# Deeper software pipeline across experts: whole-bank hidden product, reordered engine steps and earlier row gather

A Trainium2 kernel in raw Bass, reviewed for correctness before it was run.

## The reference

~~~python
import numpy as np
import jax
import jax.numpy as jnp
def _softmax(x, axis=-1):
    return jax.nn.softmax(x, axis=axis)
def _gelu(x):
    return jax.nn.gelu(x, approximate=True)
def _silu(x):
    return jax.nn.silu(x)
def _sigmoid(x):
    return jax.nn.sigmoid(x)
def _layernorm(x, axis=-1, eps=1e-05):
    m = jnp.mean(x, axis=axis, keepdims=True)
    v = jnp.var(x, axis=axis, keepdims=True)
    return (x - m) / jnp.sqrt(v + eps)
def _scatter_add(tgt, idx, src, axis=0):
    return tgt.at[idx].add(src)
def _segment_sum(src, seg, n):
    return jax.ops.segment_sum(src, seg, n)
kernel_name = 'mk_cond_resid_d1_seqx_r4_8e56b4'
def setup_inputs(seed: int=0):
    np.random.seed(seed)
    _w = jnp.asarray
    def _rec_inputs():
        import jax
        import jax.numpy as jnp
        _rk = jax.random.key(seed)
        x = -0.0003929 + 0.9999 * jax.random.normal(jax.random.fold_in(_rk, 1), (4, 512, 256), jnp.float32)
        _lenS = 512 - jax.random.randint(jax.random.fold_in(_rk, 7), (4,), 0, max(1, 512 // 4) + 1, jnp.int32)
        _lenS2 = 512 - jax.random.randint(jax.random.fold_in(_rk, 8), (4,), 0, max(1, 512 // 4) + 1, jnp.int32)
        itok_BxS_2_50255 = jax.random.randint(jax.random.fold_in(_rk, 11), (4, 512), 2, 12564, jnp.int32)
        cond_1024 = -0.00920427 + 1.00102 * jax.random.normal(jax.random.fold_in(_rk, 12), (4, 256), jnp.float32)
        return (x, itok_BxS_2_50255, cond_1024)
    x, itok_BxS_2_50255, cond_1024 = _rec_inputs()
    def _L0_cond_setup():
        import jax, jax.numpy as jnp
        import numpy as np
        HASH_PRIME = 5099
        MIN_CAPACITY = 4
        key = jax.random.key(seed)
        ks = jax.random.split(key, 8)
        B, T, D, F, E = (8, 512, 256, 512, 16)
        return {'x': jax.random.normal(ks[0], (B, T, D), dtype=jnp.float32), 'token_ids': jax.random.randint(ks[1], (B, T), 0, 50257, dtype=jnp.int32), 'shift_state': jax.random.normal(ks[2], (B, D), dtype=jnp.float32), 'time_maa_k': jax.random.uniform(ks[3], (D,), dtype=jnp.float32), 'time_maa_r': jax.random.uniform(ks[4], (D,), dtype=jnp.float32), 'w_recept': jax.random.normal(ks[5], (D, D), dtype=jnp.float32) * 0.02, 'w_key': jax.random.normal(ks[6], (E, D, F), dtype=jnp.float32) * 0.02, 'w_value': jax.random.normal(ks[7], (E, F, D), dtype=jnp.float32) * 0.02}
    _L0_cond_all = _L0_cond_setup()
    _L0_cond_in = {k: v for k, v in _L0_cond_all.items() if k in ('time_maa_k', 'time_maa_r', 'w_recept', 'w_key', 'w_value')}
    del _L0_cond_all
    return {'x': x, 'itok_BxS_2_50255': itok_BxS_2_50255, 'cond_1024': cond_1024, 'L0_cond_time_maa_k': _L0_cond_in['time_maa_k'], 'L0_cond_time_maa_r': _L0_cond_in['time_maa_r'], 'L0_cond_w_recept': _L0_cond_in['w_recept'], 'L0_cond_w_key': _L0_cond_in['w_key'], 'L0_cond_w_value': _L0_cond_in['w_value']}
def reference(x, itok_BxS_2_50255, cond_1024, L0_cond_time_maa_k, L0_cond_time_maa_r, L0_cond_w_recept, L0_cond_w_key, L0_cond_w_value):
    import jax
    import jax.numpy as jnp
    def _L0_cond_ref(x, token_ids, shift_state, time_maa_k, time_maa_r, w_recept, w_key, w_value):
        import jax, jax.numpy as jnp
        import numpy as np
        HASH_PRIME = 5099
        MIN_CAPACITY = 4
        B, T, D = x.shape
        E = w_key.shape[0]
        N = B * T
        C = max(MIN_CAPACITY, N // E)
        xprev = jnp.concatenate([shift_state[:, None, :], x[:, :-1]], axis=1)
        dxprev = xprev - x
        xk = x + dxprev * time_maa_k
        xr = x + dxprev * time_maa_r
        e_idx = token_ids.reshape(N).astype(jnp.int32) * HASH_PRIME % E
        onehot = (e_idx[:, None] == jnp.arange(E, dtype=jnp.int32)[None, :]).astype(jnp.int32)
        pos = jnp.take_along_axis(jnp.cumsum(onehot, axis=0), e_idx[:, None], axis=1)[:, 0] - 1
        keep = pos < C
        slot = jnp.where(keep, e_idx * C + pos, E * C)
        xk_flat = xk.reshape(N, D)
        buf = jnp.zeros((E * C + 1, D), dtype=x.dtype).at[slot].set(xk_flat)
        expert_in = buf[:E * C].reshape(E, C, D)
        h = jnp.square(jax.nn.relu(jnp.einsum('ecd,edf->ecf', expert_in, w_key)))
        expert_out = jnp.einsum('ecf,efd->ecd', h, w_value)
        out_pad = jnp.concatenate([expert_out.reshape(E * C, D), jnp.zeros((1, D), dtype=x.dtype)], axis=0)
        y = out_pad[slot].reshape(B, T, D)
        r = jax.nn.sigmoid(jnp.einsum('btd,ed->bte', xr, w_recept))
        return r * y
    x = x + _L0_cond_ref(x, itok_BxS_2_50255, cond_1024, L0_cond_time_maa_k, L0_cond_time_maa_r, L0_cond_w_recept, L0_cond_w_key, L0_cond_w_value)
    return x
_drawn_inputs = setup_inputs
def setup_inputs(seed=0):
    import zlib
    import numpy as np
    out = dict(_drawn_inputs(seed))
    spreads = {}
    factors = {'cond_1024': 8.0,
     'L0_cond_time_maa_k': 5.961,
     'L0_cond_time_maa_r': 8.0,
     'L0_cond_w_recept': 8.0,
     'L0_cond_w_key': 3.406,
     'L0_cond_w_value': 3.107}
    for name, (base, spread) in spreads.items():
        noise = np.random.default_rng([zlib.crc32(name.encode()), seed]).standard_normal(out[name].shape)
        drawn = base * np.exp(spread * noise) if base else spread * noise
        out[name] = jnp.asarray(drawn.astype(out[name].dtype))
    for name, factor in factors.items():
        out[name] = (out[name] * factor).astype(out[name].dtype)
    return out
~~~

## The kernel before

This version passed the check below.

~~~python
from contextlib import ExitStack
import concourse.bass as bass
from concourse import mybir
P = 128
HASH_PRIME = 5099
ALU = mybir.AluOpType
ACT = mybir.ActivationFunctionType
AX_X = mybir.AxisListType.X
F32 = mybir.dt.float32
F32R = mybir.dt.float32r
BF16 = mybir.dt.bfloat16
I32 = mybir.dt.int32
U32 = mybir.dt.uint32
SLOTS = 4
def build(nc, x, pairs, ids, consts, weights, out):
    B, T, D = x.shape
    N = B * T
    E = weights.shape[0]
    DK = D // P
    F = weights.shape[2] // (2 * DK)
    FK = F // P
    C = N // E
    K = N // P
    assert C == P and DK == 2 and E == 16 and FK == 4 and K == 16
    HALF = FK // 2 * C
    NO_ROW = 2 * N
    ROUNDS = E // SLOTS
    out_rows = out.rearrange("b t d -> (b t) d")
    with ExitStack() as ctx:
        def sb(name, shape, dt=F32):
            return ctx.enter_context(nc.sbuf_tensor(name, shape, dt))
        def psum(name, cols):
            return ctx.enter_context(nc.psum_tensor(name, [P, cols], F32))
        def sem(name):
            return ctx.enter_context(nc.semaphore(name))
        tok = sb("tok", [P, K], I32)
        tok_low = sb("tok_low", [P, K], I32)
        etab3 = sb("etab3", [P, E, K], I32)
        etab = sb("etab", [P, E, K], I32)
        not_first = sb("not_first", [P, E, K], BF16)
        k_plus1 = sb("k_plus1", [P, E, K], BF16)
        p_times_k = sb("p_times_k", [P, 1])
        slot_no = sb("slot_no", [P, C], BF16)
        earlier = sb("earlier", [P, P], BF16)
        ident = sb("ident", [P, P])
        onehot = sb("onehot", [P, E, K], BF16)
        running = sb("running", [P, E, K])
        counts = sb("counts", [P, E], BF16)
        ranked = sb("ranked", [P, E, K])
        ranked_own = sb("ranked_own", [P, E, K])
        rank = sb("rank", [P, K])
        in_slot = sb("in_slot", [P, K, C], BF16)
        base_val = sb("base_val", [P, K, E], BF16)
        k_val = sb("k_val", [P, K, E], BF16)
        empty_far = sb("empty_far", [P, E])
        gather_idx = sb("gather_idx", [P, E], I32)
        scatter_idx = sb("scatter_idx", [P, E], I32)
        cst = sb("cst", [P, DK * D + 2 * DK])
        wt = [sb(f"wt{s}", [P, 2 * DK * F]) for s in range(SLOTS)]
        pair = [sb(f"pair{s}", [P, 2 * D]) for s in range(SLOTS)]
        orow = [sb(f"orow{s}", [P, D]) for s in range(SLOTS)]
        gcur = [sb(f"gcur{s}", [P, 1], I32) for s in range(SLOTS)]
        scur = [sb(f"scur{s}", [P, 1], I32) for s in range(SLOTS)]
        dx = [sb(f"dx{s}", [P, D]) for s in range(2)]
        xT = [sb(f"xT{s}", [P, DK * C]) for s in range(2)]
        xkT = [sb(f"xkT{s}", [P, DK * C]) for s in range(2)]
        xrT = [sb(f"xrT{s}", [P, DK * C]) for s in range(2)]
        relu = sb("relu", [P, 2, HALF])
        hT = sb("hT", [P, 2, HALF])
        w_rT_hi, w_rT_lo = (sb(f"w_rT_{x}", [P, DK * D], F32R) for x in ("hi", "lo"))
        xrT_hi, xrT_lo = ([sb(f"xrT_{x}{s}", [P, DK * C], F32R) for s in range(2)] for x in ("hi", "lo"))
        w2_hi, w2_lo = ([sb(f"w2_{x}{s}", [P, FK * D], F32R) for s in range(2)] for x in ("hi", "lo"))
        hT_hi, hT_lo = (sb(f"hT_{x}", [P, 2, HALF], F32R) for x in ("hi", "lo"))
        gate = [sb(f"gate{s}", [P, D]) for s in range(2)]
        gated = [sb(f"gated{s}", [P, D]) for s in range(2)]
        ps_tr = [psum(f"ps_tr{s}", 2 * DK * C) for s in range(2)]
        ps_h = [psum(f"ps_h{s}", 512) for s in range(2)]
        ps_r = [psum(f"ps_r{s}", 512) for s in range(2)]
        ps_y = [psum(f"ps_y{s}", 512) for s in range(2)]
        ps_base = ps_r[0][:, 0:E]
        ps_list = ps_r[1][:, 0:E]
        w_rT = cst[:, 0:DK * D]
        maa_k = cst[:, DK * D:DK * D + DK]
        maa_r = cst[:, DK * D + DK:DK * D + 2 * DK]
        tok_in = sem("tok_in")
        const_in = sem("const_in")
        out_filled = sem("out_filled")
        tables = sem("tables")
        route = sem("route")
        base_done = sem("base_done")
        slots_ready = sem("slots_ready")
        list_done = sem("list_done")
        w_in = [sem(f"w_in{s}") for s in range(SLOTS)]
        pair_in = [sem(f"pair_in{s}") for s in range(SLOTS)]
        scattered = [sem(f"scattered{s}") for s in range(SLOTS)]
        dx_done = sem("dx_done")
        tr_done = sem("tr_done")
        xT_done = sem("xT_done")
        xk_done = sem("xk_done")
        xr_done = sem("xr_done")
        h_done = sem("h_done")
        relu_done = sem("relu_done")
        sq_done = sem("sq_done")
        hT_hi_done = sem("hT_hi_done")
        hT_lo_done = sem("hT_lo_done")
        w_rT_hi_done = sem("w_rT_hi_done")
        w_rT_lo_done = sem("w_rT_lo_done")
        xr_hi_done = sem("xr_hi_done")
        xr_lo_done = sem("xr_lo_done")
        w2_hi_done = sem("w2_hi_done")
        w2_lo_done = sem("w2_lo_done")
        r_done = sem("r_done")
        gate_done = sem("gate_done")
        y_done = sem("y_done")
        gated_done = sem("gated_done")
        gcur_done = sem("gcur_done")
        added = sem("added")
        R_COUNTS, R_VALUES, R_LISTS = 5, 6, 12
        def rounds(eng, body):
            for u in range(SLOTS):
                body(u, u)
            with eng.Fori(1, ROUNDS - 1) as i:
                loop_round[0] = i
                for u in range(SLOTS):
                    body(i * SLOTS + u, u)
            for u in range(SLOTS):
                body((ROUNDS - 1) * SLOTS + u, u)
        loop_round = [None]
        def round_of(e):
            return e // SLOTS if isinstance(e, int) else loop_round[0]
        def at_least(e, n):
            return e >= n if isinstance(e, int) else True
        def before(e, n):
            return e < n if isinstance(e, int) else True
        def fill(eng, batches):
            for b in batches:
                eng.dma_start(out[b].rearrange("(a t) d -> a (t d)", a=32),
                              x[b].rearrange("(a t) d -> a (t d)", a=32)).then_inc(out_filled, 16)
        block = ctx.enter_context(nc.Block())
        @block.sync
        def _(sp):
            sp.dma_start(tok[:, :], ids.rearrange("(p k) -> p k", k=K)).then_inc(tok_in, 16)
            for e in range(SLOTS):
                if e == 2:
                    sp.wait_ge(pair_in[0], 16)
                    fill(sp, range(1, B))
                sp.dma_start(wt[e][:, :], weights[e]).then_inc(w_in[e], 16)
            with sp.Fori(1, ROUNDS) as i:
                for u in range(SLOTS):
                    sp.wait_ge(hT_lo_done, i * (2 * SLOTS) + 2 * (u - SLOTS + 1))
                    sp.dma_start(wt[u][:, :], weights[bass.ds(i * SLOTS + u, 1)].rearrange("a p n -> (a p) n")
                                 ).then_inc(w_in[u], 16)
        @block.gpsimd
        def _(pool):
            pool.iota(etab3[:, :, :], [[pow(HASH_PRIME, -1, E), E], [0, K]], channel_multiplier=0).then_inc(tables, 1)
            pool.memset(not_first[:, :, :], 1.0).then_inc(tables, 1)
            pool.memset(earlier[:, :], 1.0).then_inc(tables, 1)
            pool.wait_ge(tables, 3)
            pool.memset(not_first[:, :, 0:1], 0.0).then_inc(tables, 1)
            pool.affine_select(out=earlier[:, :], in_=earlier[:, :], compare_op=ALU.is_gt, fill=0.0, base=0,
                               pattern=[[1, P]], channel_multiplier=-1).then_inc(tables, 1)
            pool.iota(p_times_k[:, :], [[0, 1]], channel_multiplier=K,
                      allow_small_or_imprecise_dtypes=True).then_inc(tables, 1)
            pool.iota(k_plus1[:, :, :], [[0, E], [1, K]], base=1, channel_multiplier=0,
                      allow_small_or_imprecise_dtypes=True).then_inc(tables, 1)
            pool.iota(slot_no[:, :], [[1, C]], base=1, channel_multiplier=0,
                      allow_small_or_imprecise_dtypes=True).then_inc(tables, 1)
            pool.memset(ident[:, :], 0.0).then_inc(tables, 1)
            pool.wait_ge(tables, 9)
            pool.affine_select(out=ident[:, :], in_=ident[:, :], compare_op=ALU.not_equal, fill=1.0, base=0,
                               pattern=[[-1, P]], channel_multiplier=1).then_inc(tables, 1)
            last_row = pool.to_reg(N - 1)
            def gather(idx, slot):
                pool.indirect_dma_start(pair[slot][:, :], None, pairs,
                                        bass.IndirectOffsetOnAxis(ap=idx.bitcast(U32), axis=0),
                                        bounds_check=last_row, oob_is_err=False).then_inc(pair_in[slot], 16)
            def difference(e, slot, nth):
                pool.wait_ge(pair_in[slot], nth * 16)
                if at_least(e, 2):
                    pool.wait_ge(tr_done, e - 1)
                pool.tensor_tensor(dx[slot % 2][:, :], pair[slot][:, 0:D], pair[slot][:, D:2 * D],
                                   ALU.subtract).then_inc(dx_done, 1)
            pool.wait_ge(route, R_LISTS)
            for e in range(SLOTS):
                gather(gather_idx[:, e:e + 1], e)
            difference(0, 0, 1)
            difference(1, 1, 1)
            def step(e, u):
                if before(e, E - 2):
                    difference(e + 2, (u + 2) % SLOTS, round_of(e) + (u + 2) // SLOTS + 1)
                pool.wait_ge(gated_done, e + 1)
                if at_least(e, SLOTS):
                    pool.wait_ge(scattered[u], round_of(e) * 16)
                pool.tensor_tensor(orow[u][:, :], pair[u][:, D:2 * D], gated[u % 2][:, :],
                                   ALU.add).then_inc(added, 1)
                pool.wait_ge(out_filled, 16 * B)
                pool.wait_ge(added, e + 1)
                pool.indirect_dma_start(out_rows, bass.IndirectOffsetOnAxis(ap=scur[u][:, :].bitcast(U32), axis=0),
                                        orow[u][:, :], None, bounds_check=last_row,
                                        oob_is_err=False).then_inc(scattered[u], 16)
                if before(e, E - SLOTS):
                    pool.wait_ge(route, R_LISTS)
                    pool.wait_ge(gcur_done, e + 1)
                    gather(gcur[u][:, :], u)
            rounds(pool, step)
            for u in range(SLOTS):
                pool.wait_ge(scattered[u], ROUNDS * 16)
        @block.scalar
        def _(act):
            act.dma_start(cst[:, :], consts).then_inc(const_in, 16)
            fill(act, range(1))
            def copy_xT(e, par):
                act.wait_ge(tr_done, e + 1)
                nc.scalar.activation(xT[par][:, :], ps_tr[par][:, 0:DK * C], ACT.Copy).then_inc(xT_done, 1)
            def round_xr(e, par):
                act.wait_ge(xr_done, e + 1)
                nc.scalar.activation(xrT_hi[par][:, :], xrT[par][:, :], ACT.Copy).then_inc(xr_hi_done, 1)
            def step(e, u):
                par = u % 2
                act.wait_ge(w_in[u], (round_of(e) + 1) * 16)
                if at_least(e, 2):
                    act.wait_ge(y_done, e - 1)
                nc.scalar.activation(w2_hi[par][:, :], wt[u][:, DK * F:2 * DK * F], ACT.Copy).then_inc(w2_hi_done, 1)
                def hidden(h):
                    act.wait_ge(h_done, e * 2 + (h + 1))
                    nc.scalar.activation(relu[:, h, :], ps_h[h][:, 0:HALF], ACT.Relu).then_inc(relu_done, 1)
                    if h == 1 and before(e, E - 1):
                        copy_xT(e + 1, (u + 1) % 2)
                    act.wait_ge(relu_done, e * 2 + (h + 1))
                    nc.scalar.activation(hT[:, h, :], relu[:, h, :], ACT.Square).then_inc(sq_done, 1)
                    act.wait_ge(sq_done, e * 2 + (h + 1))
                    nc.scalar.activation(hT_hi[:, h, :], hT[:, h, :], ACT.Copy).then_inc(hT_hi_done, 1)
                hidden(0)
                hidden(1)
                act.wait_ge(r_done, e + 1)
                nc.scalar.activation(gate[par][:, :], ps_r[par][:, 0:D], ACT.Sigmoid).then_inc(gate_done, 1)
                if before(e, E - 1):
                    round_xr(e + 1, (u + 1) % 2)
            act.wait_ge(const_in, 16)
            nc.scalar.activation(w_rT_hi[:, :], w_rT, ACT.Copy).then_inc(w_rT_hi_done, 1)
            copy_xT(0, 0)
            round_xr(0, 0)
            rounds(act, step)
        @block.vector
        def _(dve):
            n_route = [0]
            def link(ins):
                n_route[0] += 1
                ins.then_inc(route, 1)
            def linked():
                dve.wait_ge(route, n_route[0])
            dve.wait_ge(tables, 10)
            link(nc.vector.tensor_scalar(etab[:, :, :], etab3[:, :, :], E - 1, None, ALU.bitwise_and))
            dve.wait_ge(tok_in, 16)
            link(nc.vector.tensor_scalar(tok_low[:, :], tok[:, :], E - 1, None, ALU.bitwise_and))
            linked()
            link(nc.vector.tensor_tensor(onehot[:, :, :], etab[:, :, :],
                                         tok_low[:, :].rearrange("p (a k) -> p a k", a=1).broadcast_to([P, E, K]),
                                         ALU.is_equal))
            linked()
            link(nc.vector.tensor_tensor_scan(running[:, :, :].rearrange("p e k -> p (e k)"),
                                              not_first[:, :, :].rearrange("p e k -> p (e k)"),
                                              onehot[:, :, :].rearrange("p e k -> p (e k)"),
                                              0.0, ALU.mult, ALU.add))
            linked()
            link(nc.vector.tensor_copy(counts[:, :], running[:, :, K - 1]))
            nc.vector.tensor_scalar(base_val[:, :, :].rearrange("p k e -> p e k"), onehot[:, :, :],
                                    p_times_k[:, 0:1], None, ALU.mult)
            link(nc.vector.tensor_tensor(k_val[:, :, :].rearrange("p k e -> p e k"), onehot[:, :, :],
                                         k_plus1[:, :, :], ALU.mult))
            dve.wait_ge(base_done, 1)
            link(nc.vector.tensor_tensor(ranked[:, :, :], running[:, :, :],
                                         ps_base.rearrange("p (e a) -> p e a", a=1).broadcast_to([P, E, K]), ALU.add))
            linked()
            link(nc.vector.tensor_tensor(ranked_own[:, :, :], ranked[:, :, :], onehot[:, :, :], ALU.mult))
            linked()
            link(nc.vector.reduce_sum(rank[:, :], ranked_own[:, :, :].rearrange("p e k -> p k e"), AX_X))
            linked()
            for k in range(K):
                nc.vector.tensor_scalar(in_slot[:, k, :], slot_no[:, :], rank[:, k:k + 1], None,
                                        ALU.is_equal).then_inc(slots_ready, 1)
            dve.wait_ge(list_done, 1)
            link(nc.vector.tensor_scalar(gather_idx[:, :], ps_list, -1.0, 0.0, ALU.add, ALU.max))
            link(nc.vector.tensor_scalar(empty_far[:, :], ps_list, 0.0, float(NO_ROW), ALU.is_equal, ALU.mult))
            linked()
            link(nc.vector.scalar_tensor_tensor(scatter_idx[:, :], ps_list, -1.0, empty_far[:, :],
                                                ALU.add, ALU.add))
            assert n_route[0] == R_LISTS, n_route
            def lerp(e, par, dst, maa, done):
                dxT = ps_tr[par][:, DK * C:2 * DK * C]
                for k in range(DK):
                    cols = slice(k * C, (k + 1) * C)
                    ins = nc.vector.scalar_tensor_tensor(dst[par][:, cols], dxT[:, cols], maa[:, k:k + 1],
                                                         xT[par][:, cols], ALU.mult, ALU.add)
                ins.then_inc(done, 1)
            def rest(dst, whole, hi, done):
                nc.vector.tensor_tensor(dst, whole, hi.bitcast(F32), ALU.subtract).then_inc(done, 1)
            def rest_xr(e, par):
                dve.wait_ge(xr_hi_done, e + 1)
                rest(xrT_lo[par][:, :], xrT[par][:, :], xrT_hi[par][:, :], xr_lo_done)
            def rest_h(e, h):
                dve.wait_ge(hT_hi_done, e * 2 + (h + 1))
                rest(hT_lo[:, h, :], hT[:, h, :], hT_hi[:, h, :], hT_lo_done)
            def close(e, u, i):
                if not (isinstance(i, int) and i == 0):
                    dve.wait_ge(scattered[u], i * 16)
                nc.vector.tensor_copy(scur[u][:, :], scatter_idx[:, bass.ds(e, 1)])
                if before(e, E - SLOTS):
                    nc.vector.tensor_copy(gcur[u][:, :], gather_idx[:, bass.ds(e + SLOTS, 1)]).then_inc(gcur_done, 1)
                if at_least(e, 2):
                    dve.wait_ge(added, e - 1)
                dve.wait_ge(gate_done, e + 1)
                dve.wait_ge(y_done, e + 1)
                nc.vector.tensor_tensor(gated[u % 2][:, :], gate[u % 2][:, :], ps_y[u % 2][:, 0:D],
                                        ALU.mult).then_inc(gated_done, 1)
            def step(e, u):
                par, ahead = u % 2, (u + 1) % 2
                dve.wait_ge(w2_hi_done, e + 1)
                rest(w2_lo[par][:, :], wt[u][:, DK * F:2 * DK * F], w2_hi[par][:, :], w2_lo_done)
                rest_h(e, 0)
                if before(e, E - 1):
                    dve.wait_ge(xT_done, e + 2)
                    lerp(e + 1, ahead, xkT, maa_k, xk_done)
                rest_h(e, 1)
                if before(e, E - 1):
                    lerp(e + 1, ahead, xrT, maa_r, xr_done)
                    rest_xr(e + 1, ahead)
                close(e, u, round_of(e))
            dve.wait_ge(const_in, 16)
            dve.wait_ge(w_rT_hi_done, 1)
            rest(w_rT_lo[:, :], w_rT, w_rT_hi[:, :], w_rT_lo_done)
            dve.wait_ge(xT_done, 1)
            lerp(0, 0, xkT, maa_k, xk_done)
            lerp(0, 0, xrT, maa_r, xr_done)
            rest_xr(0, 0)
            rounds(dve, step)
        @block.tensor
        def _(pe):
            pe.wait_ge(tables, 10)
            pe.wait_ge(route, R_COUNTS)
            nc.tensor.matmul(ps_base, earlier[:, :], counts[:, :], start=True, stop=True).then_inc(base_done, 1)
            pe.wait_ge(route, R_VALUES)
            for k in range(K):
                pe.wait_ge(slots_ready, k + 1)
                nc.tensor.matmul(ps_list, in_slot[:, k, :], base_val[:, k, :],
                                 start=(k == 0), stop=False)
                ins = nc.tensor.matmul(ps_list, in_slot[:, k, :], k_val[:, k, :],
                                       start=False, stop=(k == K - 1))
            ins.then_inc(list_done, 1)
            def transpose(e, u):
                pe.wait_ge(dx_done, e + 1)
                for j, src in enumerate((pair[u][:, D:2 * D], dx[u % 2][:, :])):
                    for k in range(DK):
                        c0 = (j * DK + k) * C
                        ins = nc.tensor.transpose(ps_tr[u % 2][:, c0:c0 + C], src[:, k * P:(k + 1) * P], ident[:, :])
                ins.then_inc(tr_done, 1)
            def step(e, u):
                par = u % 2
                w1 = wt[u][:, 0:DK * F].rearrange("p (k f) -> p k f", k=DK)
                pe.wait_ge(w_in[u], (round_of(e) + 1) * 16)
                pe.wait_ge(xk_done, e + 1)
                for f in range(FK):
                    h, c0 = f // 2, f % 2 * C
                    for k in range(DK):
                        ins = nc.tensor.matmul(ps_h[h][:, c0:c0 + C], w1[:, k, f * P:(f + 1) * P],
                                               xkT[par][:, k * C:(k + 1) * C], start=(k == 0), stop=(k == DK - 1))
                    if f % 2 == 1:
                        ins.then_inc(h_done, 1)
                if before(e, E - 1):
                    transpose(e + 1, (u + 1) % SLOTS)
                if at_least(e, 2):
                    pe.wait_ge(gated_done, e - 1)
                parts = ((xrT_hi, w_rT_hi), (xrT_hi, w_rT_lo), (xrT_lo, w_rT_hi))
                for n, (a, b) in enumerate(parts):
                    if n == 0:
                        pe.wait_ge(xr_hi_done, e + 1)
                    if n == 2:
                        pe.wait_ge(xr_lo_done, e + 1)
                    for k in range(DK):
                        ins = nc.tensor.matmul(ps_r[par][:, 0:D], a[par][:, k * C:(k + 1) * C],
                                               b[:, k * D:(k + 1) * D], start=(n == k == 0),
                                               stop=(n == 2 and k == DK - 1))
                ins.then_inc(r_done, 1)
                parts = ((hT_hi, w2_hi), (hT_hi, w2_lo), (hT_lo, w2_hi))
                pe.wait_ge(w2_hi_done, e + 1)
                for n, (a, b) in enumerate(parts):
                    if n == 1:
                        pe.wait_ge(w2_lo_done, e + 1)
                    for f in range(FK):
                        if n != 1 and f % 2 == 0:
                            pe.wait_ge(hT_hi_done if n == 0 else hT_lo_done, e * 2 + (f // 2 + 1))
                        c0 = f % 2 * C
                        ins = nc.tensor.matmul(ps_y[par][:, 0:D], a[:, f // 2, c0:c0 + C],
                                               b[par][:, f * D:(f + 1) * D], start=(n == f == 0),
                                               stop=(n == 2 and f == FK - 1))
                ins.then_inc(y_done, 1)
            pe.wait_ge(w_rT_hi_done, 1)
            pe.wait_ge(w_rT_lo_done, 1)
            transpose(0, 0)
            rounds(pe, step)
def kernel(x, itok_BxS_2_50255, cond_1024, L0_cond_time_maa_k, L0_cond_time_maa_r, L0_cond_w_recept,
           L0_cond_w_key, L0_cond_w_value):
    import numpy as np
    import concourse.bacc as bacc
    from concourse.bass_utils import run_bass_kernel_spmd
    x, cond, ids = np.asarray(x), np.asarray(cond_1024), np.asarray(itok_BxS_2_50255)
    w_r, w_k, w_v = (np.asarray(a) for a in (L0_cond_w_recept, L0_cond_w_key, L0_cond_w_value))
    B, T, D = x.shape
    E, _, F = w_k.shape
    DK, FK = D // P, F // P
    xprev = np.concatenate([cond[:, None, :], x[:, :-1]], axis=1)
    pairs = np.ascontiguousarray(np.concatenate([xprev, x], axis=2).reshape(B * T, 2 * D))
    w1 = w_k.reshape(E, DK, P, F).transpose(0, 2, 1, 3).reshape(E, P, DK * F)
    w2 = w_v.reshape(E, FK, P, D).transpose(0, 2, 1, 3).reshape(E, P, FK * D)
    weights = np.ascontiguousarray(np.concatenate([w1, w2], axis=2))
    w_rT = w_r.T.reshape(DK, P, D).transpose(1, 0, 2).reshape(P, DK * D)
    maa = [np.asarray(a).reshape(DK, P).T for a in (L0_cond_time_maa_k, L0_cond_time_maa_r)]
    consts = np.ascontiguousarray(np.concatenate([w_rT, *maa], axis=1))
    arrays = {"x": np.ascontiguousarray(x), "pairs": pairs, "ids": np.ascontiguousarray(ids.reshape(-1)), "consts": consts, "weights": weights}
    nc = bacc.Bacc("TRN2", target_bir_lowering=False, num_devices=1)
    args = [nc.dram_tensor(n, a.shape, mybir.dt.from_np(a.dtype), kind="ExternalInput").ap()
            for n, a in arrays.items()]
    out = nc.dram_tensor("out", (B, T, D), F32, kind="ExternalOutput").ap()
    build(nc, *args, out)
    r = run_bass_kernel_spmd(nc, [arrays], core_ids=[0])
    return r.results[0]["out"]
~~~

## The change

The change spreads one expert's work over several steps, so the tensor engine runs the second product of expert e, the receptance of e+1, the first product of e+2 and the transposes of e+3 back to back. The hidden layer is no longer handled in halves: each expert fills one whole PSUM bank, and that bank and the rounded hidden tiles alternate by parity. The scalar, vector and GpSimd queues are reordered to match, with prologues that fill the pipeline. The gather of the rows four experts ahead is issued before the scatter, so it starts earlier.

~~~diff
--- before.py
+++ after.py
@@ -21,9 +21,8 @@
     FK = F // P
     C = N // E
     K = N // P
     assert C == P and DK == 2 and E == 16 and FK == 4 and K == 16
-    HALF = FK // 2 * C
     NO_ROW = 2 * N
     ROUNDS = E // SLOTS
     out_rows = out.rearrange("b t d -> (b t) d")
     with ExitStack() as ctx:
@@ -64,14 +63,14 @@
         dx = [sb(f"dx{s}", [P, D]) for s in range(2)]
         xT = [sb(f"xT{s}", [P, DK * C]) for s in range(2)]
         xkT = [sb(f"xkT{s}", [P, DK * C]) for s in range(2)]
         xrT = [sb(f"xrT{s}", [P, DK * C]) for s in range(2)]
-        relu = sb("relu", [P, 2, HALF])
-        hT = sb("hT", [P, 2, HALF])
+        relu = sb("relu", [P, FK * C])
+        hT = sb("hT", [P, FK * C])
         w_rT_hi, w_rT_lo = (sb(f"w_rT_{x}", [P, DK * D], F32R) for x in ("hi", "lo"))
         xrT_hi, xrT_lo = ([sb(f"xrT_{x}{s}", [P, DK * C], F32R) for s in range(2)] for x in ("hi", "lo"))
         w2_hi, w2_lo = ([sb(f"w2_{x}{s}", [P, FK * D], F32R) for s in range(2)] for x in ("hi", "lo"))
-        hT_hi, hT_lo = (sb(f"hT_{x}", [P, 2, HALF], F32R) for x in ("hi", "lo"))
+        hT_hi, hT_lo = ([sb(f"hT_{x}{s}", [P, FK * C], F32R) for s in range(2)] for x in ("hi", "lo"))
         gate = [sb(f"gate{s}", [P, D]) for s in range(2)]
         gated = [sb(f"gated{s}", [P, D]) for s in range(2)]
         ps_tr = [psum(f"ps_tr{s}", 2 * DK * C) for s in range(2)]
         ps_h = [psum(f"ps_h{s}", 512) for s in range(2)]
@@ -146,9 +145,9 @@
                     fill(sp, range(1, B))
                 sp.dma_start(wt[e][:, :], weights[e]).then_inc(w_in[e], 16)
             with sp.Fori(1, ROUNDS) as i:
                 for u in range(SLOTS):
-                    sp.wait_ge(hT_lo_done, i * (2 * SLOTS) + 2 * (u - SLOTS + 1))
+                    sp.wait_ge(hT_lo_done, i * SLOTS + (u - SLOTS + 1))
                     sp.dma_start(wt[u][:, :], weights[bass.ds(i * SLOTS + u, 1)].rearrange("a p n -> (a p) n")
                                  ).then_inc(w_in[u], 16)
         @block.gpsimd
         def _(pool):
@@ -182,27 +181,28 @@
                                    ALU.subtract).then_inc(dx_done, 1)
             pool.wait_ge(route, R_LISTS)
             for e in range(SLOTS):
                 gather(gather_idx[:, e:e + 1], e)
-            difference(0, 0, 1)
-            difference(1, 1, 1)
+            for e in range(3):
+                difference(e, e, 1)
             def step(e, u):
-                if before(e, E - 2):
-                    difference(e + 2, (u + 2) % SLOTS, round_of(e) + (u + 2) // SLOTS + 1)
+                if before(e, E - 3):
+                    difference(e + 3, (u + 3) % SLOTS, round_of(e) + (u + 3) // SLOTS + 1)
                 pool.wait_ge(gated_done, e + 1)
                 if at_least(e, SLOTS):
                     pool.wait_ge(scattered[u], round_of(e) * 16)
                 pool.tensor_tensor(orow[u][:, :], pair[u][:, D:2 * D], gated[u % 2][:, :],
                                    ALU.add).then_inc(added, 1)
+                if before(e, E - SLOTS):
+                    pool.wait_ge(route, R_LISTS)
+                    pool.wait_ge(added, e + 1)
+                    pool.wait_ge(gcur_done, e + 1)
+                    gather(gcur[u][:, :], u)
                 pool.wait_ge(out_filled, 16 * B)
                 pool.wait_ge(added, e + 1)
                 pool.indirect_dma_start(out_rows, bass.IndirectOffsetOnAxis(ap=scur[u][:, :].bitcast(U32), axis=0),
                                         orow[u][:, :], None, bounds_check=last_row,
                                         oob_is_err=False).then_inc(scattered[u], 16)
-                if before(e, E - SLOTS):
-                    pool.wait_ge(route, R_LISTS)
-                    pool.wait_ge(gcur_done, e + 1)
-                    gather(gcur[u][:, :], u)
             rounds(pool, step)
             for u in range(SLOTS):
                 pool.wait_ge(scattered[u], ROUNDS * 16)
         @block.scalar
@@ -214,32 +214,37 @@
                 nc.scalar.activation(xT[par][:, :], ps_tr[par][:, 0:DK * C], ACT.Copy).then_inc(xT_done, 1)
             def round_xr(e, par):
                 act.wait_ge(xr_done, e + 1)
                 nc.scalar.activation(xrT_hi[par][:, :], xrT[par][:, :], ACT.Copy).then_inc(xr_hi_done, 1)
+            def round_w2(e, u, nth):
+                act.wait_ge(w_in[u], nth * 16)
+                if at_least(e, 2):
+                    act.wait_ge(y_done, e - 1)
+                nc.scalar.activation(w2_hi[u % 2][:, :], wt[u][:, DK * F:2 * DK * F],
+                                     ACT.Copy).then_inc(w2_hi_done, 1)
             def step(e, u):
-                par = u % 2
-                act.wait_ge(w_in[u], (round_of(e) + 1) * 16)
+                par, ahead = u % 2, (u + 1) % 2
+                act.wait_ge(h_done, e + 1)
+                nc.scalar.activation(relu[:, :], ps_h[par][:, 0:FK * C], ACT.Relu).then_inc(relu_done, 1)
+                if before(e, E - 1):
+                    copy_xT(e + 1, ahead)
+                act.wait_ge(relu_done, e + 1)
+                if at_least(e, 1):
+                    act.wait_ge(hT_lo_done, e)
+                nc.scalar.activation(hT[:, :], relu[:, :], ACT.Square).then_inc(sq_done, 1)
+                act.wait_ge(sq_done, e + 1)
                 if at_least(e, 2):
                     act.wait_ge(y_done, e - 1)
-                nc.scalar.activation(w2_hi[par][:, :], wt[u][:, DK * F:2 * DK * F], ACT.Copy).then_inc(w2_hi_done, 1)
-                def hidden(h):
-                    act.wait_ge(h_done, e * 2 + (h + 1))
-                    nc.scalar.activation(relu[:, h, :], ps_h[h][:, 0:HALF], ACT.Relu).then_inc(relu_done, 1)
-                    if h == 1 and before(e, E - 1):
-                        copy_xT(e + 1, (u + 1) % 2)
-                    act.wait_ge(relu_done, e * 2 + (h + 1))
-                    nc.scalar.activation(hT[:, h, :], relu[:, h, :], ACT.Square).then_inc(sq_done, 1)
-                    act.wait_ge(sq_done, e * 2 + (h + 1))
-                    nc.scalar.activation(hT_hi[:, h, :], hT[:, h, :], ACT.Copy).then_inc(hT_hi_done, 1)
-                hidden(0)
-                hidden(1)
+                nc.scalar.activation(hT_hi[par][:, :], hT[:, :], ACT.Copy).then_inc(hT_hi_done, 1)
+                if before(e, E - 1):
+                    round_xr(e + 1, ahead)
+                    round_w2(e + 1, (u + 1) % SLOTS, round_of(e) + (u + 1) // SLOTS + 1)
                 act.wait_ge(r_done, e + 1)
                 nc.scalar.activation(gate[par][:, :], ps_r[par][:, 0:D], ACT.Sigmoid).then_inc(gate_done, 1)
-                if before(e, E - 1):
-                    round_xr(e + 1, (u + 1) % 2)
             act.wait_ge(const_in, 16)
             nc.scalar.activation(w_rT_hi[:, :], w_rT, ACT.Copy).then_inc(w_rT_hi_done, 1)
             copy_xT(0, 0)
+            round_w2(0, 0, 1)
             round_xr(0, 0)
             rounds(act, step)
         @block.vector
         def _(dve):
@@ -285,9 +290,9 @@
             linked()
             link(nc.vector.scalar_tensor_tensor(scatter_idx[:, :], ps_list, -1.0, empty_far[:, :],
                                                 ALU.add, ALU.add))
             assert n_route[0] == R_LISTS, n_route
-            def lerp(e, par, dst, maa, done):
+            def lerp(par, dst, maa, done):
                 dxT = ps_tr[par][:, DK * C:2 * DK * C]
                 for k in range(DK):
                     cols = slice(k * C, (k + 1) * C)
                     ins = nc.vector.scalar_tensor_tensor(dst[par][:, cols], dxT[:, cols], maa[:, k:k + 1],
@@ -297,11 +302,18 @@
                 nc.vector.tensor_tensor(dst, whole, hi.bitcast(F32), ALU.subtract).then_inc(done, 1)
             def rest_xr(e, par):
                 dve.wait_ge(xr_hi_done, e + 1)
                 rest(xrT_lo[par][:, :], xrT[par][:, :], xrT_hi[par][:, :], xr_lo_done)
-            def rest_h(e, h):
-                dve.wait_ge(hT_hi_done, e * 2 + (h + 1))
-                rest(hT_lo[:, h, :], hT[:, h, :], hT_hi[:, h, :], hT_lo_done)
+            def rest_h(e, par):
+                dve.wait_ge(hT_hi_done, e + 1)
+                rest(hT_lo[par][:, :], hT[:, :], hT_hi[par][:, :], hT_lo_done)
+            def rest_w2(e, u):
+                dve.wait_ge(w2_hi_done, e + 1)
+                rest(w2_lo[u % 2][:, :], wt[u][:, DK * F:2 * DK * F], w2_hi[u % 2][:, :], w2_lo_done)
+            def lerps(e, par):
+                dve.wait_ge(xT_done, e + 1)
+                lerp(par, xkT, maa_k, xk_done)
+                lerp(par, xrT, maa_r, xr_done)
             def close(e, u, i):
                 if not (isinstance(i, int) and i == 0):
                     dve.wait_ge(scattered[u], i * 16)
                 nc.vector.tensor_copy(scur[u][:, :], scatter_idx[:, bass.ds(e, 1)])
@@ -313,27 +325,27 @@
                 dve.wait_ge(y_done, e + 1)
                 nc.vector.tensor_tensor(gated[u % 2][:, :], gate[u % 2][:, :], ps_y[u % 2][:, 0:D],
                                         ALU.mult).then_inc(gated_done, 1)
             def step(e, u):
-                par, ahead = u % 2, (u + 1) % 2
-                dve.wait_ge(w2_hi_done, e + 1)
-                rest(w2_lo[par][:, :], wt[u][:, DK * F:2 * DK * F], w2_hi[par][:, :], w2_lo_done)
-                rest_h(e, 0)
+                close(e, u, round_of(e))
                 if before(e, E - 1):
-                    dve.wait_ge(xT_done, e + 2)
-                    lerp(e + 1, ahead, xkT, maa_k, xk_done)
-                rest_h(e, 1)
-                if before(e, E - 1):
-                    lerp(e + 1, ahead, xrT, maa_r, xr_done)
-                    rest_xr(e + 1, ahead)
-                close(e, u, round_of(e))
+                    rest_h(e + 1, (u + 1) % 2)
+                if before(e, E - 2):
+                    rest_xr(e + 2, u % 2)
+                    rest_w2(e + 2, (u + 2) % SLOTS)
+                if before(e, E - 3):
+                    lerps(e + 3, (u + 3) % 2)
             dve.wait_ge(const_in, 16)
             dve.wait_ge(w_rT_hi_done, 1)
             rest(w_rT_lo[:, :], w_rT, w_rT_hi[:, :], w_rT_lo_done)
-            dve.wait_ge(xT_done, 1)
-            lerp(0, 0, xkT, maa_k, xk_done)
-            lerp(0, 0, xrT, maa_r, xr_done)
+            lerps(0, 0)
+            rest_w2(0, 0)
             rest_xr(0, 0)
+            lerps(1, 1)
+            rest_h(0, 0)
+            rest_xr(1, 1)
+            rest_w2(1, 1)
+            lerps(2, 0)
             rounds(dve, step)
         @block.tensor
         def _(pe):
             pe.wait_ge(tables, 10)
@@ -353,22 +365,18 @@
                     for k in range(DK):
                         c0 = (j * DK + k) * C
                         ins = nc.tensor.transpose(ps_tr[u % 2][:, c0:c0 + C], src[:, k * P:(k + 1) * P], ident[:, :])
                 ins.then_inc(tr_done, 1)
-            def step(e, u):
-                par = u % 2
+            def first_product(e, u, nth):
                 w1 = wt[u][:, 0:DK * F].rearrange("p (k f) -> p k f", k=DK)
-                pe.wait_ge(w_in[u], (round_of(e) + 1) * 16)
+                pe.wait_ge(w_in[u], nth * 16)
                 pe.wait_ge(xk_done, e + 1)
                 for f in range(FK):
-                    h, c0 = f // 2, f % 2 * C
                     for k in range(DK):
-                        ins = nc.tensor.matmul(ps_h[h][:, c0:c0 + C], w1[:, k, f * P:(f + 1) * P],
-                                               xkT[par][:, k * C:(k + 1) * C], start=(k == 0), stop=(k == DK - 1))
-                    if f % 2 == 1:
-                        ins.then_inc(h_done, 1)
-                if before(e, E - 1):
-                    transpose(e + 1, (u + 1) % SLOTS)
+                        ins = nc.tensor.matmul(ps_h[u % 2][:, f * C:(f + 1) * C], w1[:, k, f * P:(f + 1) * P],
+                                               xkT[u % 2][:, k * C:(k + 1) * C], start=(k == 0), stop=(k == DK - 1))
+                ins.then_inc(h_done, 1)
+            def receptance(e, par):
                 if at_least(e, 2):
                     pe.wait_ge(gated_done, e - 1)
                 parts = ((xrT_hi, w_rT_hi), (xrT_hi, w_rT_lo), (xrT_lo, w_rT_hi))
                 for n, (a, b) in enumerate(parts):
@@ -380,24 +388,37 @@
                         ins = nc.tensor.matmul(ps_r[par][:, 0:D], a[par][:, k * C:(k + 1) * C],
                                                b[:, k * D:(k + 1) * D], start=(n == k == 0),
                                                stop=(n == 2 and k == DK - 1))
                 ins.then_inc(r_done, 1)
-                parts = ((hT_hi, w2_hi), (hT_hi, w2_lo), (hT_lo, w2_hi))
-                pe.wait_ge(w2_hi_done, e + 1)
-                for n, (a, b) in enumerate(parts):
-                    if n == 1:
-                        pe.wait_ge(w2_lo_done, e + 1)
+            def second_product(e, par):
+                if at_least(e, 2):
+                    pe.wait_ge(gated_done, e - 1)
+                parts = ((hT_hi, w2_hi, hT_hi_done), (hT_hi, w2_lo, w2_lo_done), (hT_lo, w2_hi, hT_lo_done))
+                for n, (a, b, ready) in enumerate(parts):
+                    if n == 0:
+                        pe.wait_ge(w2_hi_done, e + 1)
+                    pe.wait_ge(ready, e + 1)
                     for f in range(FK):
-                        if n != 1 and f % 2 == 0:
-                            pe.wait_ge(hT_hi_done if n == 0 else hT_lo_done, e * 2 + (f // 2 + 1))
-                        c0 = f % 2 * C
-                        ins = nc.tensor.matmul(ps_y[par][:, 0:D], a[:, f // 2, c0:c0 + C],
+                        ins = nc.tensor.matmul(ps_y[par][:, 0:D], a[par][:, f * C:(f + 1) * C],
                                                b[par][:, f * D:(f + 1) * D], start=(n == f == 0),
                                                stop=(n == 2 and f == FK - 1))
                 ins.then_inc(y_done, 1)
+            def step(e, u):
+                second_product(e, u % 2)
+                if before(e, E - 1):
+                    receptance(e + 1, (u + 1) % 2)
+                if before(e, E - 2):
+                    first_product(e + 2, (u + 2) % SLOTS, round_of(e) + (u + 2) // SLOTS + 1)
+                if before(e, E - 3):
+                    transpose(e + 3, (u + 3) % SLOTS)
             pe.wait_ge(w_rT_hi_done, 1)
             pe.wait_ge(w_rT_lo_done, 1)
             transpose(0, 0)
+            first_product(0, 0, 1)
+            transpose(1, 1)
+            receptance(0, 0)
+            first_product(1, 1, 1)
+            transpose(2, 2)
             rounds(pe, step)
 def kernel(x, itok_BxS_2_50255, cond_1024, L0_cond_time_maa_k, L0_cond_time_maa_r, L0_cond_w_recept,
            L0_cond_w_key, L0_cond_w_value):
     import numpy as np
~~~

## The check

The check is the build for the chip, then a run in the instruction-level simulator with its race detector on. The run must end, and the outputs must be finite and agree with the reference within bounds. The ways it can end:

A. it passes
B. a data race: two accesses to the same memory (SBUF, PSUM or DRAM) that nothing orders, a PSUM bank conflict among them
C. a semaphore race: a wait that different increments can meet, or an increment or clear that is not ordered with a wait and can change what the wait sees
D. deadlock or hang: instructions wait on each other for ever, whether the build finds the cycle, the simulator stops, or the run times out
E. NaN or inf turns up in an output or on the way
F. wrong values: finite, but they differ from the reference by more than the check allows
G. a read of memory that was never written or still holds another tile's data, or an access out of bounds
H. the build refuses the kernel: no space, an operand or instruction that the hardware rules do not allow, or a check of the builder such as low-precision accumulation
I. the chip stops the program with an error

## The review, before the run

**Semaphore counts.** `h_done`, `relu_done`, `sq_done`, `hT_hi_done` and `hT_lo_done` now rise once per expert. The weight loader waits for `i * SLOTS + (u - SLOTS + 1)`, which is e-3, so `rest_h(e-4)` is complete. That implies `first_product(e-4)`, through `h_done` and `hT_hi_done`. It also implies `round_w2(e-4)` and `rest_w2(e-4)`, which stand earlier in their queues. Slot `wt[u]` is free. The `nth` values are right: in step 2, `first_product(4, 0, 0+1+1)` waits for 32.

**PSUM.** There are eight one-bank tensors.
- `ps_h[e%2]`: `first_product(e+2)` follows `second_product(e)`. That product waits for `hT_hi_done >= e+1`, which is after Relu(e) read the bank. The four column groups run one after another, so a later `start` clears only the written-bits of finished groups. This agrees with the Trainium skill's "PSUM — Partial Sum Buffer".
- `ps_tr`: `transpose(e+3)` reuses the bank of e+1. It follows `receptance(e+1)`, whose `xr_hi_done >= e+2` implies both lerps of e+1 and its `copy_xT`. In the prologue, `transpose(2, 2)` follows `receptance(0, 0)`.
- `ps_r` and `ps_y`: both writers wait for `gated_done >= e-1`. The routing reads of `ps_base` and `ps_list` precede all lerps in the vector queue.

**SBUF reuse.**
- `hT`: Square(e) waits for `hT_lo_done >= e`.
- `hT_hi[par]`: `y_done >= e-1` covers the matmul reader of e-2.
- `hT_lo` and `w2_lo`: the vector engine has passed `close`'s `y_done` wait.
- `w2_hi`: `round_w2(e+1)` waits for `y_done >= e`.
- `xkT`: `lerps(e+3)` follows `rest_h(e+1)`, so `first_product(e+1)` is done.
- `xrT`: before `lerps(e+3)`, `rest_xr(e+2)` waits for `xr_hi_done >= e+3`, which implies `lerps(e+2)` and, ahead of it in the vector queue, `rest_xr(e+1)`.
- `xrT_hi`: before `round_xr(e+1)`, the scalar queue has waited for `r_done >= e` in step e-1.
- `xT`: protected by the `transpose` ordering above.
- `gate`: `receptance(e)` waits for `gated_done >= e-1`.
- `dx`: `difference(e+3)` waits for `tr_done >= e+2`.

**Gather moved ahead of scatter.** `pair[u]` is last read by the add, and `added >= e+1` now precedes the gather. Its transposes finished before `gated_done >= e+1`. `gcur[u]` is rewritten in `close(e)`, after `rest_h(e)`, which already implies that gather(e) landed. `scur` and `orow` are still held by `scattered[u]`.

**Least trusted place.** SP runs `sp.wait_ge(pair_in[0], 16)` before its fills. Formerly the second gather on `pair_in[0]` came after `out_filled >= 64`, hence after that wait. Now it comes before, and nothing else forces SP past the wait: expert 0 needs only `w_in[0]` and `w_in[1]`.

The wait still cannot be met wrongly. GpSimd itself waits for 16 in `difference(0, 0, 1)` before it can issue the second gather. The two DMAs are therefore never in flight together, and 16 always means that the first one landed. This avoids the shared-semaphore hazard in the skill's "DMA: Bandwidth & Descriptors". Late increments beside a lower wait already existed in the passing version, for example `added >= e-1` beside add(e-1).

**Deadlock.** Prologue: T(0), lerps(0), FP(0), T(1), R(0). Relu(0) and `copy_xT(1)` then permit lerps(1) and FP(1). Beyond its gather, D(2) needs only `tr_done >= 1`, so T(2) runs, and `copy_xT(2)` in scalar step 1 permits lerps(2).

Steady state: `lerps(e+3)` needs scalar step e+2 to reach `copy_xT`. That needs FP(e+2) and T(e+3) from PE step e, and R(e+1) for the preceding gate. PE step e needs only vector work through step e-1. D(e+3) stands ahead of the `gated_done >= e+1` wait. No cycle exists.

Tail: the guards E-1, E-2 and E-3 stop each stage at expert 15.

**Build and numerics.** `HALF` has no remaining use. The extra hidden tiles add 4 KiB per partition. The split products keep the same terms and accumulation order.

Chances: A 87, B 4, C 4, D 2, E 0, F 1, G 1, H 1, I 0.

Forecast: A

## The result

The version passed the check.

## Why

The version passed, so the build was accepted, the run ended, no race was reported and the outputs were within bounds. The lines below explain why. The consequences given for each slip are read from the code, and none of those variants was run.

**The single `hT` buffer.** `hT_hi` and `hT_lo` became pairs, but `hT` stayed one tile. The scalar engine writes it with `Square` and the vector engine reads it in `rest_h`. The new line `act.wait_ge(hT_lo_done, e)` holds Square(e) until `rest_h(e-1)` has finished.

No other wait covers this:
- The first product of e needs nothing of the vector queue later than `lerps(e)`, which stands there before `rest_h(e-1)`.
- `y_done >= e-1` reaches back only to `rest_h(e-2)`.
- The preceding gate's `r_done >= e` needs `rest_xr(e-1)`, which also stands before `rest_h(e-1)`.

Without the wait, Square(e) could overwrite `hT` under its reader, which is a data race.

**The gather moved ahead of the scatter.** Its target `pair[u]` is read by the add into `orow[u]`. Formerly the scatter's `pool.wait_ge(added, e + 1)` stood between the two. The change gives the gather its own copy of that wait. Without it the gather could write `pair[u]` while the add still read it. The transposes of the same slot are covered by `gated_done >= e+1`.

**The recounted semaphores.** `hT_lo_done` now rises once per expert, and the loader waits for `i * SLOTS + (u - SLOTS + 1)`. With the old formula, trip i = 1, u = 3 would wait for 8 + 0 = 8. That is the weight load of expert 7, and the eighth increment is `rest_h(7)`, which needs those weights. SP would hang.

**The hidden bank.** One expert fills `ps_h[u % 2]` with four column groups, each begun with `start=(k == 0)`. The groups run one after another, so a later start clears the written-bits only of finished groups and leaves their data. Reuse two experts later is ordered twice. `second_product(e)` waits for `hT_hi_done >= e+1`. The first product of e+2 also waits for `xk_done`, which reaches back through `copy_xT(e+2)` to a point after Relu(e).

**`pair_in[0]` and SP.** The second gather on this semaphore no longer waits for the fills, so it may be issued before SP has passed `sp.wait_ge(pair_in[0], 16)`. GpSimd has itself waited for 16 in `difference(0, 0, 1)` by then. Every one of the first sixteen counts therefore belongs to the first gather, and SP cannot be released by a mixture.

**Some of the other pairs.** `w2_hi` is held by `y_done`, `xrT_hi` by `r_done`, `dx` by `tr_done`, and `hT_lo` and `w2_lo` by the `y_done` wait in `close`.

The evidence does not settle whether the new order is faster, how large the numerical error is, or which of the doubled orderings could be dropped.

## On a chip

`scur[u]` is copied by a vector instruction with no increment of its own, and GpSimd trusts the later `gated_done` for it. The Trainium skill's "VectorE: DVE Perf Modes" says that the drain after a vector instruction is no data-visibility fence, so the simulator pass leaves that point open, as it was before the change. Timing, and the chip's own rounding in the float32r copies and its activation results, are also left open; nothing shown covers a chip run.

## The review in hindsight

The forecast of A was right. What decided it was following each buffer to its last reader under the new order, and then working through `pair_in[0]`. The review saw that the moved gather had lost its old ordering through `out_filled`. It closed the doubt with GpSimd's own wait in `difference(0, 0, 1)`.

One real gap is that the lists leave out `xrT_lo`, `relu` and `gated`. All three are safe. `rest_xr(e+2)` follows `close(e)`, whose `gate_done >= e+1` implies that `receptance(e)` has finished. Relu(e) follows the scalar engine's own `sq_done` wait of the step before. `gated` keeps its `added >= e-1` wait in `close`.

The review states the `hT` wait in one line without saying that it is the only thing ordering that pair. Like `relu`, `hT` is a hidden-layer tile that was not doubled, and it is the one of the two that another engine reads.

## What to carry to other kernels

When a pipeline is deepened, list the buffers that stayed single beside those that were doubled, and for each single one find the wait that holds the next writer behind its last reader. When an asynchronous copy is moved ahead of another instruction, check which waits it used to inherit from that instruction and whether it now has its own. When a semaphore changes from two increments per trip to one, recompute every wait on it with real trip numbers, including those on other engines. When a DMA semaphore is used again while an older wait on it may still be pending, check whether the issuer has already waited for the earlier transfer's full count.
